# A change to a kernel

A Trainium2 kernel in raw Bass. Each change is traced through the code before it is run; then its result is given, and at the end why.

## The kernel

This version passes the check below. Parts that the changes do not touch are left out, as marked.

~~~python
import numpy as np
import concourse.bass as bass
from concourse import mybir
from contextlib import ExitStack
F32 = mybir.dt.float32
BF16 = mybir.dt.bfloat16
F32R = mybir.dt.float32r
F16 = mybir.dt.float16
I32 = mybir.dt.int32
U32 = mybir.dt.uint32
ALU = mybir.AluOpType
ACT = mybir.ActivationFunctionType
# ... lines 13 to 19 left out
D = 256
# ... lines 21 to 24 left out
LANES = 128
ET = -(-((EDGES + NB * (LANES - 1)) // LANES) // 4) * 4
AHEAD = 4
EXPERTS = 8
RELS = 8
# ... lines 30 to 46 left out
COLS = {"conv_bias": 3 * 3 * KD, "bn_gamma": 2 * KD, "bn_beta": 2 * KD, "moe0_ln_g": KD * (EXPERTS + 1),
# ... lines 48 to 50 left out
def col(k, name, first=0, count=1):
    at = sum(w for n, w in COLS.items() if list(COLS).index(n) < list(COLS).index(name))
    if isinstance(first, int):
        return k.col[:, at + first:at + first + count]
    return k.col[:, bass.ds(first + at, count)]
class Kernel:
    def __init__(self, nc, ins, out):
        self.nc, self.ins, self.out = nc, ins, out
# ... lines 59 to 63 left out
    def sem(self, name):
        self.layer_sems.append(self.nc.alloc_semaphore(name))
        return self.layer_sems[-1]
# ... lines 67 to 72 left out
        self.eng, self.sem, self.n = eng, sem, 0
# ... lines 74 to 77 left out
def open_slots(eng, *sems):
    for s in sems:
        eng.sem_inc(s, 1)
def tile_blocks(k, pe, i):
    word = pe.value_load(k.e_blk[0:1, bass.ds(i, 1)], min_val=0, max_val=8 ** 8 - 1)
    of = []
    for _ in range(8):
        of.append(k.nc.s_assert_within(word % 8, min_val=0, max_val=NB - 1, skip_runtime_bounds_check_because=(
            "every digit counts which of the blocks 1 to NB - 1 start at its tile or before it")))
# ... lines 87 to 92 left out
def mix_basis(k, v, basis, w, l, r, b):
    at = bass.ds(r * RELS + b, 1)
    to = w[:, :, bass.ds(r, 1), :] if not isinstance(r, int) else w[:, :, r:r + 1, :]
    base = basis[:, b:b + 1].rearrange("p o a n -> p a o n")
    if b == 0:
        return v.tensor_scalar(to, base, k.coeff[:, l, at], None, ALU.mult)
    return v.scalar_tensor_tensor(to, base, k.coeff[:, l, at], to, ALU.mult, ALU.add)
def edges(k):
    nc, P = k.nc, k.psum
    with ExitStack() as st:
# ... lines 103 to 128 left out
        rows = k.sem("edge_row_totals")
# ... lines 130 to 146 left out
        with nc.Block() as block:
# ... lines 148 to 164 left out
            def _(dve):
# ... lines 166 to 182 left out
                c(v.tensor_tensor(member[:, :, :], ge[:, 0:NB, :], ge[:, 1:NB + 1, :], ALU.subtract))
                for b in range(NB):
                    c(v.tensor_tensor_scan(count[:, b, :], ones[:, :], member[:, b, :], 0.0, ALU.mult, ALU.add))
                v.tensor_copy(tot[0:EP, 0, 0:NB], count[:, :, EC - 1]).then_inc(rows, 1)
# ... lines 187 to 266 left out
            def _(pool):
                pool.wait_ge(laned, 1)
                with pool.Fori(0, EC // 15) as i:
                    for g in range(3):
                        pool.wait_ge(lanes_used[g], i + 1)
                        nc.gpsimd.tensor_tensor(
                            hot[g][:, :, :], iota[0:EP, 0:LANES].unsqueeze(1).to_broadcast([EP, 5, LANES]),
                            lane[:, 0, bass.ds(i * 15 + g * 5, 5)].unsqueeze(2).to_broadcast([EP, 5, LANES]),
                            ALU.subtract).then_inc(lanes_far[g], 1)
                pool.wait_ge(unpacked, 1)
                with pool.Fori(0, ET // 8) as i:
                    for g in range(2):
                        pool.wait_ge(dhot_used[g], i + 1)
                        nc.gpsimd.tensor_tensor(
                            dhot[g][:, :, :], iota[:, 0:NP].unsqueeze(1).to_broadcast([LANES, 4, NP]),
                            k.e_ldst[:, bass.ds(i * 8 + g * 4, 4)].unsqueeze(2).to_broadcast([LANES, 4, NP]),
                            ALU.subtract).then_inc(dhot_far[g], 1)
# ... lines 284 to 298 left out
            def _(pe):
                t = nc.tensor
                open_slots(pe, *put_used, *lanes_used, *dhot_used, *shot_used)
                pe.wait_ge(rows, 1)
# ... lines 303 to 307 left out
                with pe.Fori(0, EC // 15) as i:
                    for n in range(15):
# ... lines 310 to 315 left out
                        if n % 5 == 4:
                            pe.wait_ge(put_used[s], i * 3 + n // 5 + 2)
                            pe.sem_inc(lanes_used[g], 1)
# ... lines 319 to 324 left out
                with pe.Fori(0, ET // 8) as i:
                    of = tile_blocks(k, pe, i * 2)
                    for n in range(8):
# ... lines 328 to 337 left out
                        if s == 3:
                            pe.wait_ge(shot_used[3], i * 2 + g + 2)
                            pe.sem_inc(dhot_used[g], 1)
# ... lines 341 to 359 left out
def normalize(k, name, x, xn, xT, rms=False, weight=None, pre=None):
    nc, P = k.nc, k.psum
    with ExitStack() as st:
# ... lines 363 to 370 left out
        with nc.Block() as block:
            @block.vector
            def _(dve):
                c, v = Chain(dve, step), nc.vector
                if pre is not None:
# ... lines 376 to 387 left out
                for b in range(NB):
# ... lines 389 to 391 left out
                    else:
                        v.tensor_scalar(xn[:, b, :], x[:, b, :], mv[:, b, 0:1], rs[:, 0, b:b + 1], ALU.subtract,
# ... lines 394 to 399 left out
            def _(act):
# ... lines 401 to 404 left out
                for m in range(KD):
                    scale = 1.0 if weight is None else weight[:, m:m + 1]
# ... lines 407 to 409 left out
def attention(k, name, qT, kT, v, vcols, oT, neg, times, meanwhile=None):
# ... lines 411 to 413 left out
    with ExitStack() as st:
# ... lines 415 to 426 left out
        with nc.Block() as block:
            @block.gpsimd
            def _(pool):
# ... lines 430 to 434 left out
                for d in range(NB):
# ... lines 436 to 440 left out
                    if meanwhile is not None:
# ... lines 442 to 444 left out
            def _(pe):
# ... lines 446 to 460 left out
                open_slots(pe, mixed[0])
# ... lines 462 to 483 left out
            def _(act):
# ... lines 485 to 489 left out
                open_slots(act, wT_ready)
# ... lines 491 to 500 left out
            def _(dve):
# ... lines 502 to 508 left out
                def add(block_, h, n):
                    s = h % 2
                    dve.wait_ge(mixed[s], n)
                    at = bass.ds(block_ * NP, NP) if not isinstance(block_, int) else \
                        slice(block_ * NP, block_ * NP + NP)
                    to = oT[s * HD:(s + 1) * HD, h // 2, at]
                    vec.tensor_tensor(to, P[s * HD:(s + 1) * HD, 6 + s, 0:NP], to, ALU.add).then_inc(taken[s], 1)
                vec.memset(wT[1][:, :, :], 0.0).then_inc(wT_cleared, 1)
                open_slots(dve, *taken)
# ... lines 518 to 540 left out
def conv_project(k, i, basis=None):
# ... lines 542 to 545 left out
    with nc.Block() as block:
# ... lines 547 to 568 left out
        def _(sp):
            sp.dma_start(k.brow[0:1, 0:D], k.ins["L0_gnn_bv"][i:i + 1]).then_inc(loaded, 16)
            if basis is not None:
# ... lines 572 to 584 left out
def batch_norm(k, i):
    nc, P = k.nc, k.psum
    name = f"bn{i}"
    with ExitStack() as st:
# ... lines 589 to 594 left out
        with nc.Block() as block:
            @block.vector
            def _(dve):
# ... lines 598 to 607 left out
                v.tensor_tensor(f[:, 3, :], col(k, "bn_beta", KD * i, KD), f[:, 3, :], ALU.subtract).then_inc(ready, 1)
# ... lines 609 to 661 left out
def add_to_x(k, name, what):
    done = k.sem(f"{name}_added")
    with k.nc.Block() as block:
        @block.vector
        def _(dve):
            k.nc.vector.tensor_tensor(k.x[:, :, :], k.x[:, :, :], what[:, :, :], ALU.add).then_inc(done, 1)
def softmax8(k, c, v, p, small, exp_to, exp_done, exp_wait):
# ... lines 669 to 671 left out
    v.tensor_tensor(p, p, wide(small[:, 0, :]), ALU.subtract).then_inc(exp_to, 1)
# ... lines 673 to 687 left out
def route(k, name, xT, tiles, router, bias, top, floor):
    nc, P = k.nc, k.psum
    with ExitStack() as st:
# ... lines 691 to 699 left out
        with nc.Block() as block:
            @block.sync
            def _(sp):
                if bias is not None:
                    sp.dma_start(brow[:, :], k.ins[bias].rearrange("(a n) -> a n", a=1)).then_inc(loaded, 16)
            @block.tensor
            def _(pe):
                t = nc.tensor
                if bias is not None:
                    pe.wait_ge(loaded, 16)
                for b in range(NB):
                    for kk in range(tiles):
                        m = t.matmul(P[0:NP, 0, b * EXPERTS:(b + 1) * EXPERTS], xT[:, kk, b * NP:(b + 1) * NP],
                                     col(k, router, kk * EXPERTS, EXPERTS), start=(kk == 0),
                                     stop=(kk == tiles - 1 and bias is None))
                    if bias is not None:
                        m = t.matmul(P[0:NP, 0, b * EXPERTS:(b + 1) * EXPERTS], k.ones[0:1, 0:NP], brow[:, :],
                                     start=False, stop=True)
                m.then_inc(logits, 1)
            @block.scalar
            def _(act):
                act.wait_ge(to_exp, 1)
                nc.scalar.activation(g[:, :, :], g[:, :, :], ACT.Exp).then_inc(exped, 1)
            @block.vector
            def _(dve):
                c, v = Chain(dve, step), nc.vector
                dve.wait_ge(logits, 1)
                c(v.tensor_copy(g[:, :, :], P[0:NP, 0, 0:NB * EXPERTS].rearrange("p (b e) -> p b e", b=NB)))
                softmax8(k, c, v, g[:, :, :], small, to_exp, exped, 1)
                rank8(k, c, v, g, rank[:, :, :], pair, tie)
                c(v.tensor_scalar(rank[:, :, :], rank[:, :, :], float(top), None, ALU.is_lt))
                c(v.tensor_tensor(g[:, :, :], g[:, :, :], rank[:, :, :], ALU.mult))
                if floor is not None:
                    c(v.tensor_reduce(small[:, 0, :], g[:, :, :], AX.X, ALU.add))
                    c(v.tensor_scalar(small[:, 0, :], small[:, 0, :], floor, None, ALU.add))
                    c(v.reciprocal(small[:, 1, :], small[:, 0, :]))
                    c(v.tensor_tensor(g[:, :, :], g[:, :, :],
                                      small[:, 1, :].unsqueeze(2).to_broadcast([NP, NB, EXPERTS]), ALU.mult))
    k.stack = k.all
def down(k, pe, hT, w, brow, tiles, rows, i, s, given, taken):
    P, t = k.psum, k.nc.tensor
    for b in range(NB):
        q = (NB * s + b) % 2
        pe.wait_ge(taken[q], i * NB + ((NB * s + b) // 2 + 1))
        for kk in range(tiles):
            m = t.matmul(P[0:NP, 6 + q, 0:D], hT[0:rows, kk, b * NP:(b + 1) * NP], w[0:rows, kk, :],
                         start=(kk == 0), stop=(brow is None and kk == tiles - 1))
        if brow is not None:
            m = t.matmul(P[0:NP, 6 + q, 0:D], k.ones[0:1, 0:NP], brow, start=False, stop=True)
        m.then_inc(given[q], 1)
def gather_outputs(k, dve, acc, i, s, given, taken):
    for b in range(NB):
        q = (NB * s + b) % 2
        dve.wait_ge(given[q], i * NB + (NB * s + b) // 2 + 1)
        k.nc.vector.scalar_tensor_tensor(acc[:, b, :], k.psum[0:NP, 6 + q, 0:D],
                                         k.gate[:, b, bass.ds(i * 2 + s, 1)], acc[:, b, :], ALU.mult,
                                         ALU.add).then_inc(taken[q], 1)
def cut(v, x, high, low, done):
    done(v.tensor_copy(high, x))
    return v.tensor_tensor(low, x, high.bitcast(F32), ALU.subtract)
def products3(t, to, w, x, start, stop):
    for n, (a, b) in enumerate(((0, 0), (1, 0), (0, 1))):
        last = t.matmul(to, w[a], x[b], start=start and n == 0, stop=stop and n == 2, skip_group_check=True)
    return last
def experts(k, name, pairs, tiles, rows, ring, w1_of, w2_of, acc, b2_of=None, b1=None, affine=None, gated=False):
    nc, P = k.nc, k.psum
# ... lines 766 to 771 stand in the diff
        raw1 = [k.sb(f"{name}_raw1_{s}", [128, NW, KD, HW]) for s in range(2)]
        raw2 = [k.sb(f"{name}_raw2_{s}", [rows, PT, D]) for s in range(2)]
        w1 = [k.sb(f"{name}_w1_{s}", [128, 2, NW, KD, rows], F32R) for s in range(ring)]
        w2 = [k.sb(f"{name}_w2_{s}", [rows, 2, D], F32R) for s in range(ring)]
        xs = 2 if affine else 1
        xe = [k.sb(f"{name}_x_{s}", [128, 2, KD, WC], F32R) for s in range(xs)]
        x = k.sb(f"{name}_x", [128, KD, NC]) if affine else k.xT
        g = [k.sb(f"{name}_g{s}", [rows, WC]) for s in range(2)]
        h = [k.sb(f"{name}_product{s}", [rows, WC]) for s in range(2)] if gated else None
        hT = [k.sb(f"{name}_hT{s}", [rows, 2, WC], F32R) for s in range(2)]
        zero = k.sb(f"{name}_zero", [1, 2 * D], F32R)
        one = k.sb(f"{name}_one", [1, NP], F32R)
        if b2_of is not None:
            b2raw = k.sb(f"{name}_b2raw", [1, 2 * D])
            b2 = k.sb(f"{name}_b2", [1, 2, 2 * D], F32R)
# ... lines 787 to 793 stand in the diff
        def nth(i, s, m, slots):
            return (i * 2 + s) * (tiles // slots) + m // slots
        def acc_of(b):
            return P[0:NP, 4 + b // 2, (b % 2) * D:(b % 2 + 1) * D]
# ... lines 798 to 820 stand in the diff
                        e, n = i * 2 + s, 0
                        def done(ins):
# ... lines 823 to 842 stand in the diff
            @block.tensor
            def _(pe):
                t = nc.tensor
                def down(m, ready):
                    pe.wait_ge(h_ready[m % 2], ready)
                    hidden, w = hT[m % 2], w2[m % ring]
                    for b in range(NB):
                        last = products3(t, acc_of(b), [hidden[:, n, b * NP:(b + 1) * NP] for n in range(2)],
                                         [w[:, n, :] for n in range(2)], False, False)
                    if m == tiles - 1:
                        for b in range(3):
                            last = t.matmul(P[0:NP, 4 + b, :], zero[:, 0:NP], zero[:, :], start=False, stop=True)
                    last.then_inc(step_done[m % ring], 1)
                open_slots(pe, *step_done[:ring - 1])
                pe.wait_ge(cleared, 1)
                for b in range(3):
                    t.matmul(P[0:NP, 4 + b, :], zero[:, 0:NP], zero[:, :], start=True, stop=False)
                if not affine:
                    pe.wait_ge(x_ready[0], 1)
                with pe.Fori(0, pairs) as i:
                    for s in range(2):
                        if affine:
                            pe.wait_ge(x_ready[s], i + 1)
                        xp = xe[s] if affine else xe[0]
                        for m in range(tiles):
                            q, c = m % U, m % ring
                            pe.wait_ge(w_ready[c], nth(i, s, m, ring) + 1)
                            for n in range(NW):
                                pe.wait_ge(up3_taken if n else up_taken[q], nth(i, s, m, U) + 1)
                                for a in range(2):
                                    for kk in range(KD):
                                        last = products3(
                                            t, P[0:rows, 2 * (n + q) + a, 0:WC // 2],
                                            [w1[c][:, r, n, kk, :] for r in range(2)],
                                            [xp[:, r, kk, a * WC // 2:(a + 1) * WC // 2] for r in range(2)],
                                            kk == 0, kk == KD - 1)
                                last.then_inc(up3_given if n else up_given[q], 1)
                            if m == 1:
                                pe.wait_ge(output_taken, i * 2 + s + 1)
                                for b in range(3):
                                    if b2_of is None:
                                        t.matmul(P[0:NP, 4 + b, :], zero[:, 0:NP], zero[:, :], start=True, stop=False)
                                    else:
                                        for r in range(2):
                                            t.matmul(P[0:NP, 4 + b, :], one[:, :], b2[:, r, :], start=(r == 0),
                                                     stop=False)
                            down((m - 1) % tiles, nth(i, s, m + 1, 2) + 1)
                down(tiles - 1, pairs * tiles + 1)
            @block.scalar
            def _(act):
                open_slots(act, *up_taken)
                with act.Fori(0, pairs) as i:
                    for s in range(2):
                        for m in range(tiles):
                            q = m % U
                            act.wait_ge(up_given[q], nth(i, s, m, U) + 1)
                            act.wait_ge(h_ready[m % 2], nth(i, s, m, 2) + 1)
                            nc.scalar.activation(g[m % 2][:, :].rearrange("p (a n) -> p a n", a=2),
                                                 P[0:rows, 2 * q:2 * q + 2, 0:WC // 2], ACT.Silu if gated else ACT.Gelu,
                                                 bias=0.0 if gated else b1(i * 2 + s, m)).then_inc(up_taken[q], 1)
            @block.vector
            def _(dve):
                v = nc.vector
                cuts = KD if affine else 0
                def done(ins, count):
                    ins.then_inc(high_part, 1)
                    dve.wait_ge(high_part, count)
                def make_x(e, slot, kk, count):
                    done(v.tensor_scalar(x[:, kk, :], k.xT[:, kk, :], col(k, affine[0], e + kk * (EXPERTS + 1)),
# ... lines 912 to 917 stand in the diff
                        last = v.scalar_tensor_tensor(acc[:, b, :], acc_of(b), column(b), acc[:, b, :], ALU.mult,
                                                      ALU.add)
                    last.then_inc(output_taken, 1)
                open_slots(dve, h_ready[0])
                if gated:
                    open_slots(dve, up3_taken)
                v.memset(acc[:, :, :], 0.0)
                v.tensor_copy(one[:, :], k.ones[0:1, 0:NP])
                for r in range(2):
                    v.tensor_copy(w2[ring - 1][:, r, :], k.zeros[0:rows, 0:D])
                    v.tensor_copy(hT[1][:, r, 0:WC // 2], k.zeros[0:rows, 0:WC // 2])
                    v.tensor_copy(hT[1][:, r, WC // 2:WC], k.zeros[0:rows, 0:WC // 2])
                    for xp in xe:
                        v.tensor_copy(xp[:, r, :, NC:WC], k.zeros[:, 0:KD * (WC - NC)].rearrange(
                            "p (a n) -> p a n", a=KD))
# ... lines 933 to 938 stand in the diff
                        last = make_x(0, 0, kk, 2 * kk + 2)
                    else:
                        last = cut(v, x[:, kk, :], xe[0][:, 0, kk, 0:NC], xe[0][:, 1, kk, 0:NC],
                                   lambda ins: done(ins, kk + 1))
                last.then_inc(x_ready[0], 1)
                with dve.Fori(0, pairs) as i:
                    for s in range(2):
                        n = 0
                        per = tiles + 2 * cuts
                        for m in range(tiles):
                            q = m % 2
                            dve.wait_ge(up_taken[m % U], nth(i, s, m, U) + 2)
                            dve.wait_ge(step_done[(m - 2) % ring], nth(i, s, m - 2, ring) + 2)
                            tile = g[q][:, :]
                            if gated:
                                dve.wait_ge(up3_given, nth(i, s, m, 1) + 1)
                                v.tensor_tensor(h[q][:, :].rearrange("p (a n) -> p a n", a=2), P[0:rows, 2:4, 0:WC // 2],
                                                tile.rearrange("p (a n) -> p a n", a=2), ALU.mult
                                                ).then_inc(up3_taken, 1)
                                dve.wait_ge(up3_taken, nth(i, s, m, 1) + 2)
                                tile = h[q][:, :]
                            n += 1
# ... lines 961 to 966 stand in the diff
                                n += 2
                                ins = make_x(i * 2 + s + 1, 1 - s, (m - 3) // 2, (i * 2 + s) * per + (ahead + n))
                                if m == 5:
                                    ins.then_inc(x_ready[1 - s], 1)
                read_output(2 * pairs, lambda b: k.gate[:, b, 2 * pairs - 1:2 * pairs])
    k.stack = k.all
def moe0(k):
    normalize(k, "ln_moe0", k.x, k.xn, k.xT)
    route(k, "moe0_route", k.xT, KD, "moe0_router", "L0_ffn_br", 2, 0.0)
    normalize(k, "ln_moe0_inner", k.xn, k.xn, k.xT)
    experts(k, "moe0", EXPERTS // 2, 8, 128, 4,
            lambda sp, e, n: k.ins["L0_ffn_W1"][bass.ds(e, 1)].rearrange("o (a p) n -> p (o a) n", p=128),
            lambda sp, e: k.ins["L0_ffn_W2"][bass.ds(e, 1)].rearrange("o (a p) n -> p (o a) n", p=128),
            k.o, lambda sp, e: k.ins["L0_ffn_b2"][bass.ds(e, 1), :],
            lambda e, m: col(k, "moe0_b1", e * 8 + m), ("moe0_ln_g", "moe0_ln_b"))
    add_to_x(k, "moe0", k.o)
def sage(k):
    nc, P = k.nc, k.psum
    normalize(k, "ln_sage", k.x, k.xn, k.xT)
    with ExitStack() as st:
        k.stack = st
        w = k.sb("sage_w", [128, 2, KD, D])
        brow = k.sb("sage_b", [1, D])
        aggT = k.sb("sage_aggT", [128, KD, NC])
        rdeg = k.sb("sage_rdeg", [NP, 2, NB])
        z = k.sb("sage_z", [NP, NB, D])
        loaded, agg, agg_ready, own, neigh, step = (k.sem(f"sage_{s}") for s in (
            "loaded", "agg", "agg_copied", "own_products", "neighbour_products", "step"))
        with nc.Block() as block:
            @block.sync
            def _(sp):
                for n, m in enumerate(("W_self", "W_neigh")):
                    sp.dma_start(w[:, n], k.ins[f"L1_gnn_{m}"].rearrange("(a p) n -> p a n", p=128)
                                 ).then_inc(loaded, 16)
                sp.dma_start(brow[:, :], k.ins["L1_gnn_b"].rearrange("(a n) -> a n", a=1)).then_inc(loaded, 16)
            @block.tensor
            def _(pe):
                t = nc.tensor
                for m in range(KD):
                    for a in range(2):
                        for j in range(NB):
                            ins = t.matmul(P[:, 2 * m + a, 0:HC], k.xn[:, j, m * 128:(m + 1) * 128],
                                           k.CT[:, j, a * HC:(a + 1) * HC], start=(j == 0), stop=(j == NB - 1))
                    ins.then_inc(agg, 1)
                pe.wait_ge(loaded, 16 * 3)
                for b in range(NB):
                    q = b % 2
                    if b >= 2:
                        pe.wait_ge(step, b - 1)
                    for kk in range(KD):
                        t.matmul(P[0:NP, 4 + q, 0:D], k.xT[:, kk, b * NP:(b + 1) * NP], w[:, 0, kk, :],
                                 start=(kk == 0), stop=False)
                    t.matmul(P[0:NP, 4 + q, 0:D], k.ones[0:1, 0:NP], brow[:, :], start=False,
                             stop=True).then_inc(own, 1)
                    pe.wait_ge(agg_ready, KD)
                    for kk in range(KD):
                        ins = t.matmul(P[0:NP, 6 + q, 0:D], aggT[:, kk, b * NP:(b + 1) * NP], w[:, 1, kk, :],
                                       start=(kk == 0), stop=(kk == KD - 1))
                    ins.then_inc(neigh, 1)
# ... lines 1026 to 1045 left out
def route_graph(k):
    nc, P = k.nc, k.psum
    CAPACITY = -(-NODES * 5 // (4 * EXPERTS))
    with ExitStack() as st:
# ... lines 1050 to 1064 left out
        with nc.Block() as block:
# ... lines 1066 to 1094 left out
            def _(dve):
# ... lines 1096 to 1118 left out
                v.tensor_tensor(val[:, 2:3], val[:, 1:2], val[:, 0:1], ALU.subtract).then_inc(to_exp, 1)
# ... lines 1120 to 1125 left out
def moe1(k):
# ... lines 1127 to 1132 left out
    experts(k, "moe1", 1, hidden, 128, 4,
# ... lines 1134 to 1158 left out
def gather_tiles(k, pool, index, idx, idx_ready, idx_seen, free, rows, table, gathered):
    with pool.Fori(0, ET // 8) as i:
        for g in range(2):
# ... lines 1162 to 1164 left out
            for s in range(4):
                pool.wait_ge(free[s], i * 2 + g + 1)
                pool.sem_inc(idx_seen, 1)
                nc.gpsimd.indirect_dma_start(
                    out=rows[s][:, :], out_offset=None, in_=table,
                    in_offset=bass.IndirectOffsetOnAxis(ap=idx[g][:, s:s + 1], axis=0)).then_inc(gathered[s], 16)
def rgcn_layer(k, l, w1):
    nc, P = k.nc, k.psum
    name = f"rgcn{l}"
    with ExitStack() as st:
        k.stack = st
        w = (k.rgcn_w0, w1)[l]
# ... lines 1177 to 1180 left out
        rows = [k.sb(f"{name}_rows{s}", [LANES, D]) for s in range(4)]
# ... lines 1182 to 1189 left out
        with nc.Block() as block:
# ... lines 1191 to 1200 left out
            def _(pool):
                pool.wait_ge(stored[0], 16 * 3)
                pool.wait_ge(stored[1], 16 * 2)
                gather_tiles(k, pool, k.e_row, idx, idx_ready, idx_seen, used, rows, k.table_rows, gathered)
            @block.vector
            def _(dve):
# ... lines 1207 to 1213 left out
                def onehots(i):
                    for s in range(4):
                        at = bass.ds(i * 4 + s, 1)
                        dve.wait_ge(used[s], i + 1)
                        v.tensor_scalar(hot[s][:, :], k.const[:, C_IOTA:C_IOTA + NP], k.e_ldst[:, at],
                                        k.e_w[:, at], ALU.is_equal, ALU.mult).then_inc(hot_ready[s], 1)
                beside = 4 * RELS if l == 0 else 0
                if l == 0:
                    dve.wait_ge(k.basis_loaded, BASIS_LOADS + 16 * RELS)
                    with dve.Fori(0, RELS) as r:
                        for q in range(4):
                            onehots(r * 4 + q)
                            for b in range(2 * q, 2 * q + 2):
                                mix_basis(k, v, basis, w1, 1, r, b).then_inc(mixed, 1)
# ... lines 1228 to 1238 left out
            def _(pe):
                t = nc.tensor
                open_slots(pe, *used)
# ... lines 1242 to 1252 left out
                with pe.Fori(0, ET // 4) as i:
                    of = tile_blocks(k, pe, i)
                    for s in range(4):
# ... lines 1256 to 1258 left out
                        t.matmul(k.psum_flat[0:NP, bass.ds(b * D + 4 * 512, D)], hot[s][:, :], rows[s][:, :],
# ... lines 1260 to 1277 left out
def rgcn(k):
    normalize(k, "ln_rgcn", k.x, k.xn, k.xT)
    with ExitStack() as st:
        k.stack = st
        w1 = k.sb("rgcn_w1", [128, KD, RELS, D])
        rgcn_layer(k, 0, w1)
        turn_o(k, "rgcn_mid", k.o)
        rgcn_layer(k, 1, w1)
    k.stack = k.all
def moe2_attention(k):
# ... lines 1288 to 1290 left out
    with ExitStack() as outer:
# ... lines 1292 to 1294 left out
        with ExitStack() as st:
# ... lines 1296 to 1302 left out
            with nc.Block() as block:
# ... lines 1304 to 1311 left out
                def _(pe):
                    t = nc.tensor
                    pe.wait_ge(loaded, 16 * 6)
                    for g in range(4):
                        at = 4 * (g % 2)
                        if g >= 2:
                            pe.wait_ge(raw_taken, g - 1)
                        for n in range(2):
                            for a in range(2):
                                for kk in range(KD):
                                    m = t.matmul(P[:, at + 2 * n + a, 0:HC],
# ... lines 1323 to 1326 left out
                    pe.wait_ge(raw_taken, 4)
                    for b in range(NB):
                        for kk in range(KD):
                            m = t.matmul(P[0:NP, b, 0:D // 2], k.xT[:, kk, b * NP:(b + 1) * NP], wv[:, kk, :],
                                         start=(kk == 0), stop=(kk == KD - 1))
                    m.then_inc(vs, 1)
                @block.vector
                def _(dve):
                    c, v = Chain(dve, step), nc.vector
                    iota = k.const[0:NP, C_IOTA:C_IOTA + NC]
                    c(v.memset(k.oT[:, :, :], 0.0))
                    c(v.memset(neg[:, NB, :], 0.0))
                    for b in range(NB):
                        c(v.tensor_scalar(causal[:, b, :], iota, k.const[0:NP, C_ROW + b:C_ROW + b + 1], None,
                                          ALU.is_le))
                        c(v.tensor_scalar(neg[:, b, :], iota, k.const[0:NP, C_ROW + b:C_ROW + b + 1], NEG,
                                          ALU.is_gt, ALU.mult))
                    dve.wait_ge(loaded, 16 * 6)
                    for g in range(4):
                        dve.wait_ge(raw, g + 1)
                        at = 4 * (g % 2)
                        for n in range(2):
                            c(v.tensor_tensor(part[:, n, :].rearrange("p (a n) -> p a n", a=2),
                                              P[:, at + 2 * n:at + 2 * n + 2, 0:HC],
                                              rope[:, n, :].rearrange("p (a n) -> p a n", a=2), ALU.mult))
                        to = (k.qT if g < 2 else k.kT)[:, g % 2, 0:NC]
                        c(v.tensor_tensor(to, part[:, 0, :], part[:, 1, :], ALU.add))
                        v.tensor_scalar(to, to, 1.0, None, ALU.mult).then_inc(raw_taken, 1)
                        dve.wait_ge(raw_taken, g + 1)
                    dve.wait_ge(vs, 1)
                    v.tensor_copy(k.v[:, :, 0:D // 2], P[0:NP, 0:NB, 0:D // 2])
        attention(k, "causal", k.qT, k.kT, k.v, [0, 0, 64, 64], k.oT_padded, neg, causal)
    with ExitStack() as st:
        k.stack = st
        wo = k.sb("wo", [128, KD, D])
        loaded, out = k.sem("wo_loaded"), k.sem("wo_products")
        with nc.Block() as block:
            @block.sync
            def _(sp):
                sp.dma_start(wo[:, :, :], k.ins["moe2_wo"].rearrange("(a p) n -> p a n", p=128)).then_inc(loaded, 16)
            @block.tensor
            def _(pe):
                pe.wait_ge(loaded, 16)
                for b in range(NB):
                    for kk in range(KD):
                        m = nc.tensor.matmul(P[0:NP, b, 0:D], k.oT[:, kk, b * NP:(b + 1) * NP], wo[:, kk, :],
                                             start=(kk == 0), stop=(kk == KD - 1))
                    m.then_inc(out, 1)
            @block.vector
            def _(dve):
                for b in range(NB):
                    dve.wait_ge(out, b + 1)
                    nc.vector.tensor_tensor(k.z[:, b, :], k.xn[:, b, :], P[0:NP, b, 0:D], ALU.add)
    k.stack = k.all
HID = int(8 / 3 * D)
HT = 6
HR = -(-HID // HT)
def moe2(k):
# ... lines 1385 to 1391 stand in the diff
            k.o, gated=True)
    add_to_x(k, "moe2_z", k.z)
    add_to_x(k, "moe2", k.o)
def edge_conv(k):
    nc, P = k.nc, k.psum
    normalize(k, "ln_edge", k.x, k.xn, k.xT)
    W = 2 * D
    with ExitStack() as st:
        k.stack = st
        own = k.sb("edge_own", [NP, 2, NB, W], F32R)
        ident = k.sb("edge_ident", [128, 128], F32R)
        sums = k.sb("edge_sums", [NP, NB, W])
        with ExitStack() as st2:
            k.stack = st2
            w1 = k.sb("edge_w1", [128, 4, W])
            brow = k.sb("edge_b1", [1, W])
            other = k.sb("edge_other", [NP, NB, W])
            whole_own = k.sb("edge_whole_own", [NP, W])
            loaded, products, copied, stored, taken, step = (k.sem(f"edge_node_{s}") for s in (
                "loaded", "products", "copied", "stored", "taken", "step"))
            with nc.Block() as block:
                @block.sync
                def _(sp):
                    sp.dma_start(w1[:, :, :], k.ins["L3_gnn_W1"].rearrange("(a p) n -> p a n", p=128)
                                 ).then_inc(loaded, 16)
                    sp.dma_start(brow[:, :], k.ins["L3_gnn_b1"].rearrange("(a n) -> a n", a=1)).then_inc(loaded, 16)
                    for b in range(NB):
                        sp.wait_ge(copied, b + 1)
                        sp.dma_start(k.node_tables[b * NP:(b + 1) * NP, :], other[:, b, :]).then_inc(stored, 16)
                    sp.wait_ge(stored, 16 * NB)
                @block.tensor
                def _(pe):
                    t = nc.tensor
                    pe.wait_ge(loaded, 32)
                    for b in range(NB):
                        q = 2 * (b % 2)
                        if b >= 2:
                            pe.wait_ge(taken, b - 1)
                        for kk in range(KD):
                            t.matmul(P[0:NP, q, :], k.xT[:, kk, b * NP:(b + 1) * NP], w1[:, KD + kk, :],
                                     start=(kk == 0), stop=(kk == KD - 1))
                        for kk in range(KD):
                            t.matmul(P[0:NP, q + 1, :], k.xT[:, kk, b * NP:(b + 1) * NP], w1[:, kk, :],
                                     start=(kk == 0), stop=False)
                        t.matmul(P[0:NP, q + 1, :], k.ones[0:1, 0:NP], brow[:, :], start=False,
                                 stop=True).then_inc(products, 1)
                @block.vector
                def _(dve):
                    c, v = Chain(dve, step), nc.vector
                    v.tensor_copy(ident[:, :], k.const[:, C_ID:C_ID + 128])
                    for b in range(NB):
                        q = 2 * (b % 2)
                        dve.wait_ge(products, b + 1)
                        v.tensor_copy(other[:, b, :], P[0:NP, q, :]).then_inc(copied, 1)
                        dve.wait_ge(copied, b + 1)
                        v.tensor_tensor(whole_own[:, :], P[0:NP, q + 1, :], other[:, b, :],
                                        ALU.subtract).then_inc(taken, 1)
                        dve.wait_ge(taken, b + 1)
                        c(v.tensor_copy(own[:, 0, b, :], whole_own[:, :]))
                        c(v.tensor_tensor(own[:, 1, b, :], whole_own[:, :], own[:, 0, b, :].bitcast(F32),
                                          ALU.subtract))
        with ExitStack() as st2:
# ... lines 1454 to 1459 left out
            idx_ready, idx_seen, whole, cleared = (k.sem(f"edge_{n}") for n in (
                "idx_ready", "idx_seen", "whole", "cleared"))
            idx = [k.sb(f"edge_idx{s}", [LANES, 4], U32) for s in range(2)]
            rows = [k.sb(f"edge_rows{s}", [LANES, W]) for s in range(4)]
# ... lines 1464 to 1470 left out
            with nc.Block() as block:
                @block.gpsimd
                def _(pool):
                    gather_tiles(k, pool, k.e_srci, idx, idx_ready, idx_seen, rows_free, rows, k.node_rows, gathered)
                @block.tensor
                def _(pe):
# ... lines 1477 to 1493 left out
                    open_slots(pe, *mine, *used)
# ... lines 1495 to 1517 left out
                def _(act):
# ... lines 1519 to 1525 left out
                    open_slots(act, *high_ready)
# ... lines 1527 to 1536 left out
                def _(dve):
                    v = nc.vector
                    def onehot(i, n):
                        s, m = eights(i, n)
                        dve.wait_ge(used[s], m + 1)
                        at = slice(n, n + 1) if isinstance(i, int) else bass.ds(i * 8 + n, 1)
                        v.tensor_scalar(hot[s][:, :], k.const[:, C_IOTA:C_IOTA + NP + 1], k.e_ldst[:, at], None,
                                        ALU.is_equal).then_inc(hot_ready[s], 1)
                    def split(q, count):
                        dve.wait_ge(high_ready[q], count)
                        v.scalar_tensor_tensor(low[q][:, :], pre[q][:, :], 0.0, high[q][:, :].bitcast(F32), ALU.max,
                                               ALU.subtract).then_inc(low_ready[q], 1)
                    open_slots(dve, *rows_free)
                    v.memset(pre[3][:, :], 0.0).then_inc(cleared, 1)
                    v.tensor_copy(high[3][:, :], k.zeros[:, 0:W]).then_inc(cleared, 1)
                    dve.wait_ge(cleared, 2)
                    for n in range(3):
                        onehot(0, n)
                    with dve.Fori(0, ET // 8) as i:
                        for n in range(8):
# ... lines 1557 to 1561 left out
                            v.tensor_tensor(pre[q][:, :], P[:, 6 + n % 2, :], rows[q][:, :],
# ... lines 1563 to 1567 left out
        with ExitStack() as st2:
            k.stack = st2
            w2 = k.sb("edge_w2", [128, 4, D])
            b2 = k.sb("edge_b2", [NP, D])
# ... lines 1572 to 1576 left out
            with nc.Block() as block:
                @block.sync
                def _(sp):
                    sp.dma_start(w2[:, :, :], k.ins["L3_gnn_W2"].rearrange("(a p) n -> p a n", p=128)
                                 ).then_inc(loaded, 16)
                    sp.dma_start(b2[:, :], k.ins["edge_b2"]).then_inc(loaded, 16)
                @block.tensor
                def _(pe):
# ... lines 1585 to 1592 left out
                    for b in range(NB):
                        for kk in range(4):
                            ins = t.matmul(P[0:NP, b, 0:D], sumsT[:, kk, b * NP:(b + 1) * NP], w2[:, kk, :],
# ... lines 1596 to 1605 left out
                def _(dve):
# ... lines 1607 to 1610 left out
                    for b in range(NB):
                        dve.wait_ge(out, b + 1)
                        c(v.scalar_tensor_tensor(y[:, b, :], b2[:, :], k.deg[:, b:b + 1], P[0:NP, b, 0:D], ALU.mult,
# ... lines 1614 to 1617 left out
def moe3(k):
    nc, P = k.nc, k.psum
    tiles = 8
    normalize(k, "ln_moe3", k.x, k.xn, k.xT)
    with ExitStack() as outer:
        k.stack = outer
        hT = k.sb("moe3_hT", [128, tiles, NC])
        with ExitStack() as st:
            k.stack = st
            w1 = k.sb("moe3_w1", [128, KD, tiles * 128])
            loaded = k.sem("moe3_w1_loaded")
            given, taken = ([k.sem(f"moe3_up_{n}{s}") for s in range(2)] for n in ("given", "taken"))
            with nc.Block() as block:
                @block.sync
                def _(sp):
                    sp.dma_start(w1[:, :, :], k.ins["L3_ffn_W1"].rearrange("(a p) n -> p a n", p=128)
                                 ).then_inc(loaded, 16)
                @block.tensor
                def _(pe):
                    pe.wait_ge(loaded, 16)
                    for m in range(tiles):
# ... lines 1639 to 1641 left out
                        for a in range(2):
                            for kk in range(KD):
                                ins = nc.tensor.matmul(P[:, 2 * q + a, 0:HC], w1[:, kk, m * 128:(m + 1) * 128],
# ... lines 1645 to 1648 left out
                def _(act):
                    for m in range(tiles):
# ... lines 1651 to 1654 left out
        route(k, "moe3_route", hT, tiles, "moe3_router", "L3_ffn_bg", 1, None)
        with ExitStack() as st:
            k.stack = st
            wd = [k.sb(f"moe3_wd{s}", [128, tiles, D]) for s in range(2)]
# ... lines 1659 to 1661 left out
            cleared = k.sem("moe3_cleared")
            with nc.Block() as block:
# ... lines 1664 to 1673 left out
                def _(pe):
                    open_slots(pe, *w_used)
                    with pe.Fori(0, EXPERTS // 2) as i:
                        for s in range(2):
                            pe.wait_ge(w_loaded[s], i * 32 + 32)
                            down(k, pe, hT, wd[s], bd[s][:, :], tiles, 128, i, s, given, taken)
# ... lines 1680 to 1682 left out
                def _(dve):
                    open_slots(dve, *taken)
                    nc.vector.memset(k.o[:, :, :], 0.0).then_inc(cleared, 1)
                    dve.wait_ge(cleared, 1)
# ... lines 1687 to 1691 left out
def store(k):
    done = k.sem("stored")
    with k.nc.Block() as block:
        @block.sync
        def _(sp):
            sp.dma_start(k.out.rearrange("(b p) d -> p b d", b=NB), k.x[:, :, :]).then_inc(done, 16)
            sp.wait_ge(done, 16)
STAGES = [edges, conv_layers, moe0, sage, moe1, rgcn, moe2, edge_conv, moe3, store]
def build(nc, ins, out, stages=None):
# ... lines 1701 to 1748 left out
def layout(i):
# ... lines 1750 to 1753 left out
    def tiles(v):
# ... lines 1755 to 1761 left out
    c = {"conv_bias": tiles(np.stack([i["L0_gnn_bq"], i["L0_gnn_bk"], i["L0_gnn_bs"]], 1)),
         "bn_gamma": tiles(i["L0_gnn_bn_gamma"]), "bn_beta": tiles(i["L0_gnn_bn_beta"]),
         "moe0_ln_g": padded(i["L0_ffn_ln_g"]), "moe0_ln_b": padded(i["L0_ffn_ln_b"]),
         "moe0_b1": tiles(i["L0_ffn_b1"]), "moe3_b1": tiles(i["L3_ffn_b1"]),
         "ln1_w": tiles(i["L2_ffn_ln1_w"]), "ln2_w": tiles(i["L2_ffn_ln2_w"]),
# ... lines 1767 to 1781 left out
    wide = lambda w: np.concatenate([w, np.zeros((EXPERTS, HT * HR - HID, D), np.float32)], 1)
# ... lines 1783 to 1802 left out
    ins = {n: nc.dram_tensor(f"in_{n}", a.shape, mybir.dt.from_np(a.dtype), kind="ExternalInput").ap()
           for n, a in arrays.items()}
# ... lines 1805 to 1808 left out
~~~

## The check

Each version is built for the chip and then run in the instruction-level simulator with its race detector on. The run must end, and the outputs must be finite and agree with the reference within bounds. A version can fail by a data race, a semaphore race, a deadlock, NaN or inf, wrong values, a read of memory that it has not written, or a refusal by the build. The simulator fills memory that was never written with NaN and refuses most reads of bytes that still belong to an earlier tile. The race detector takes semaphore waits and drains, with what follows from them, as order. Queue order serves between TensorE's matmuls and transposes, except in the row-tile case below; on another engine it does not order a compute instruction's write after an earlier compute instruction's read, whatever the distance. It also counts as data races, when nothing orders them, two engines on one PSUM bank and 32-partition quadrant, reads included; two matmuls from different row tiles of one tiling mode into one bank and quadrant; and two Pool instructions in which different Q7 cores both read or both write the same 16 partitions, the cores being counted from each operand's start partition. A wait on an engine's compute instruction covers its earlier compute instructions. Most reads of SBUF or PSUM bytes last written under another tensor's name are refused, padding included.

## Change 1, to the kernel above

~~~diff
--- before.py
+++ after.py
@@ -766,6 +766,9 @@
     NW = 2 if gated else 1
     U = 1 if gated else 2
     PT = tiles // 2
+    LEAD = ring - 2
+    biased = 2 if b2_of is not None else 0
+    piece_loads = [16 * (NW + 1 + biased), 16 * (NW + 1)]
     HW = PT * rows
     with ExitStack() as st:
         k.stack = st
@@ -787,7 +790,8 @@
         two = lambda n: [k.sem(f"{name}_{n}{s}") for s in range(2)]
         raw_loaded, raw_used, h_ready, x_ready = (two(n) for n in ("raw_loaded", "raw_used", "h_ready", "x_ready"))
         up_given, up_taken = ([k.sem(f"{name}_{n}{s}") for s in range(U)] for n in ("up_given", "up_taken"))
-        w_ready, step_done = ([k.sem(f"{name}_{n}{s}") for s in range(ring)] for n in ("w_ready", "step_done"))
+        w_high, w_ready, step_done = ([k.sem(f"{name}_{n}{s}") for s in range(ring)] for n in (
+            "w_high", "w_ready", "step_done"))
         weight_part, high_part, activated, up3_given, up3_taken, output_taken, cleared, waited = (k.sem(f"{name}_{n}") for n in (
             "weight_part", "high_part", "activated", "up3_given", "up3_taken", "output_taken", "cleared",
             "waited"))
@@ -798,23 +802,24 @@
         with nc.Block() as block:
             @block.sync
             def _(sp):
+                def load(e, p, n_before):
+                    sp.wait_ge(raw_used[p], n_before + 1)
+                    for n in range(NW):
+                        sp.dma_start(raw1[p][:, n], w1_of(sp, e, n)[:, :, p * HW:(p + 1) * HW]
+                                     ).then_inc(raw_loaded[p], 16)
+                    sp.dma_start(raw2[p][:, :, :], w2_of(sp, e)[:, p * PT:(p + 1) * PT, :]
+                                 ).then_inc(raw_loaded[p], 16)
+                    if biased and p == 0:
+                        for n in range(2):
+                            sp.dma_start(b2raw[:, n * D:(n + 1) * D], b2_of(sp, e)).then_inc(raw_loaded[p], 16)
                 with sp.Fori(0, pairs) as i:
                     for s in range(2):
-                        e = i * 2 + s
                         for p in range(2):
-                            sp.wait_ge(raw_used[p], e + 1)
-                            for n in range(NW):
-                                sp.dma_start(raw1[p][:, n], w1_of(sp, e, n)[:, :, p * HW:(p + 1) * HW]
-                                             ).then_inc(raw_loaded[p], 16)
-                            sp.dma_start(raw2[p][:, :, :], w2_of(sp, e)[:, p * PT:(p + 1) * PT, :]
-                                         ).then_inc(raw_loaded[p], 16)
-                            if b2_of is not None and p == 0:
-                                for n in range(2):
-                                    sp.dma_start(b2raw[:, n * D:(n + 1) * D], b2_of(sp, e)).then_inc(raw_loaded[p], 16)
+                            load(i * 2 + s, p, i * 2 + s)
+                load(0, 0, 2 * pairs)
             @block.gpsimd
             def _(pool):
                 v = nc.gpsimd
-                biased = 2 if b2_of is not None else 0
                 open_slots(pool, *raw_used)
                 with pool.Fori(0, pairs) as i:
                     for s in range(2):
@@ -823,20 +828,19 @@
                             nonlocal n
                             n += 1
                             ins.then_inc(weight_part, 1)
-                            pool.wait_ge(weight_part, e * (3 * tiles + biased) + n)
-                            pool.sem_inc(waited, 1)
+                            pool.wait_ge(weight_part, e * (tiles + biased) + n)
                         for m in range(tiles):
                             p, c = m // PT, m % ring
-                            pool.wait_ge(step_done[c], nth(i, s, m, ring) + 1)
-                            pool.wait_ge(raw_loaded[p], e * (16 * (NW + 1 + biased * (p == 0))) +
-                                         16 * (NW + 1 + biased * (p == 0)))
-                            pool.sem_inc(waited, 1)
+                            pool.wait_ge(w_high[c], nth(i, s, m, ring) + 1)
                             if m == 0 and biased:
+                                pool.sem_inc(waited, 1)
                                 done(v.tensor_copy(b2[:, 0, :], b2raw[:, :]))
                                 done(v.tensor_tensor(b2[:, 1, :], b2raw[:, :], b2[:, 0, :].bitcast(F32), ALU.subtract))
                             at = m % PT
-                            done(cut(v, raw1[p][:, :, :, at * rows:(at + 1) * rows], w1[c][:, 0], w1[c][:, 1], done))
-                            cut(v, raw2[p][:, at, :], w2[c][:, 0, :], w2[c][:, 1, :], done).then_inc(w_ready[c], 1)
+                            done(v.tensor_tensor(w1[c][:, 1], raw1[p][:, :, :, at * rows:(at + 1) * rows],
+                                                 w1[c][:, 0].bitcast(F32), ALU.subtract))
+                            v.tensor_tensor(w2[c][:, 1, :], raw2[p][:, at, :], w2[c][:, 0, :].bitcast(F32),
+                                            ALU.subtract).then_inc(w_ready[c], 1)
                             pool.wait_ge(w_ready[c], nth(i, s, m, ring) + 1)
                             if at == PT - 1:
                                 pool.sem_inc(raw_used[p], 1)
@@ -912,6 +916,11 @@
                                          col(k, affine[1], e + kk * (EXPERTS + 1)), ALU.mult, ALU.add), count - 1)
                     return cut(v, x[:, kk, :], xe[slot][:, 0, kk, 0:NC], xe[slot][:, 1, kk, 0:NC],
                                lambda ins: done(ins, count))
+                def high_weights(e, m):
+                    p, c, at = m // PT, m % ring, m % PT
+                    dve.wait_ge(raw_loaded[p], e * piece_loads[p] + piece_loads[p])
+                    v.tensor_copy(w1[c][:, 0], raw1[p][:, :, :, at * rows:(at + 1) * rows])
+                    v.tensor_copy(w2[c][:, 0, :], raw2[p][:, at, :]).then_inc(w_high[c], 1)
                 def read_output(e, column):
                     dve.wait_ge(step_done[ring - 1], e * (tiles // ring) + 1)
                     for b in range(NB):
@@ -933,6 +942,8 @@
                 v.tensor_copy(zero[:, :], k.zeros[0:1, :]).then_inc(cleared, 1)
                 dve.wait_ge(cleared, 1)
                 dve.sem_inc(h_ready[1], 1)
+                for m in range(LEAD):
+                    high_weights(0, m)
                 ahead = 2 * KD if affine else KD
                 for kk in range(KD):
                     if affine:
@@ -961,6 +972,8 @@
                             count = (i * 2 + s) * per + (ahead + n)
                             cut(v, tile, hT[q][:, 0, :], hT[q][:, 1, :],
                                 lambda ins: done(ins, count)).then_inc(h_ready[q], 1)
+                            far = m + LEAD
+                            high_weights(i * 2 + (s + far // tiles), far % tiles)
                             if m == 0:
                                 read_output(i * 2 + s, lambda b: k.gate_before[:, b, bass.ds(i * 2 + s, 1)])
                             if affine and m in (3, 5):
@@ -1385,7 +1398,7 @@
     moe2_attention(k)
     normalize(k, "rms2", k.z, k.xn, k.xT, rms=True, weight=col(k, "ln2_w", 0, KD))
     route(k, "moe2_route", k.xT, KD, "moe2_router", None, 2, 1e-9)
-    experts(k, "moe2", EXPERTS // 2, HT, HR, 3,
+    experts(k, "moe2", EXPERTS // 2, HT, HR, HT,
             lambda sp, e, n: k.ins[("moe2_w1", "moe2_w3")[n]][bass.ds(e, 1)].rearrange(
                 "o (a p) n -> p (o a) n", p=128),
             lambda sp, e: k.ins["moe2_w2"][bass.ds(e, 1)].rearrange("o (a p) n -> p (o a) n", p=HR),
~~~

### Trace

1. The hunks, in order.
 - Constants: `LEAD = ring - 2`, `biased`, and `piece_loads`, the raw_loaded total per piece.
 - Semaphores: a new list `w_high`, one per ring slot.
 - sync: the loads move into `load(e, p, n_before)`, and one trailing `load(0, 0, 2 * pairs)` is added.
 - gpsimd: the high copies and the waits on `step_done` and `raw_loaded` go. `w_high[c]` is waited on instead, and the `weight_part` factor becomes `tiles + biased`.
 - vector: `high_weights` is added, waiting on raw_loaded, writing `w1[c][:, 0]` and `w2[c][:, 0, :]`, and incrementing `w_high`.
 - vector prologue: `high_weights(0, m)` runs for m in range(LEAD).
 - vector loop: `high_weights` runs for `far = m + LEAD`.
 - moe2: the ring goes from 3 to HT = 6.

2. Shapes. moe0 has tiles 8, ring 4, PT 4, LEAD 2, NW 1, biased 2, so piece_loads = [64, 32]. moe2 has tiles 6, ring 6, PT 3, LEAD 4, NW 2, biased 0, so piece_loads = [48, 48]. The moe1 tile count `hidden` stands in lines left out.

3. Does piece_loads match the DMAs? In `load`, moe0 piece 0 issues one w1, one w2 and two b2 DMAs: 64. Piece 1 issues two: 32. moe2 issues two w1 and one w2 per piece: 48. `e * piece_loads[p] + piece_loads[p]` is the full total through expert e. DMAs for e+1 cannot fill the count early, because `sp.wait_ge(raw_used[p], n_before + 1)` holds them until Pool has consumed expert e. The counts are sound.

4. Is the slot free when DVE writes the high part? `far = m + ring - 2` lies in slot (m-2) % ring, and the same trip has already passed `dve.wait_ge(step_done[(m - 2) % ring], nth(i, s, m - 2, ring) + 2)`.
 - moe0, e=0: at m=0, slot 2 needs 0 - 1 + 2 = 1, which the opening gives. At m=1, slot 3 needs 1, from PE's initial `down(7)` on the zero weights. At m=2, slot 0 needs 2, from `down(0)` issued in PE's m=1.
 - moe2: at m=2, slot 0 needs e + 2, from the opening plus e + 1 downs.

 The up matmuls of tile m-2 precede its down on PE, and matmuls complete in program order by the Trainium skill's TensorE page. The increment therefore covers both w1 and w2 reads. The zeroed `w2[ring - 1]` is also read before its overwrite.

5. Is Pool's low write ordered after PE's reads without its own step_done wait? Pool waits on `w_high[c]` at nth + 1. DVE raises it only after its step_done wait, so the order follows transitively. The increment rides on the w2 copy, and a wait on an engine's instruction covers the earlier w1 copy. In the prologue, slots 0 to LEAD-1 are fresh. Only DVE increments `w_high`, so no other increment can meet the wait.

6. Pool counts: each tile has one `done` (the w1 subtraction), plus two for b2 at m=0. moe0 gives 8 + 2 = 10 per expert, matching `e * (tiles + biased) + n`. moe2 gives 6. PE waits on `w_ready`, which follows both low writes, and each of those follows the high copies.

7. b2 and b2raw: the read of b2raw follows w_high[0], and DVE had waited for all 64 counts of piece 0. b2 is overwritten for expert e after high_weights(e, 0), run at m=6 of e-1 behind step_done[0] >= 2e + 1. That is down(4), after the b2 matmuls of m=1. This is ordered.

8. Raw buffer reuse: `pool.sem_inc(raw_used[p], 1)` follows Pool's wait on w_ready for the last tile of the piece. Pool had passed every w_high of the piece, so DVE's reads are finished too before SP reloads.

9. Can the lookahead block in the middle of the loop? moe0, DVE m=6 of e wants piece 0 of e+1. That needs Pool past tile 3 of e, whose high part was issued at m=1. moe2, m=2 wants (e+1, tile 0), which needs Pool past tile 2 of e, issued before trip e's m=0. moe2, m=5 has far = 9 and wants (e+1, tile 3), which is `p = 3 // 3 = 1`. That needs raw_used[1] after tile 5 of e, whose high was issued at m=1. Pool's wait on w_high can be met each time, and SP then loads expert e+1. The middle trips progress.

10. The last trip of moe0: i=3, s=1, e=7. m=6 gives far 8, so (8, tile 0). m=7 gives far 9, so (8, tile 1). Both have p=0 and need raw_loaded[0] >= 8 * 64 + 64 = 576. The loop supplies 512 and `load(0, 0, 8)` supplies 64 more, its wait raw_used[0] >= 9 being met by the opening plus eight. This closes. Expert 0's data is a harmless stand-in, since its tiles are never multiplied.

11. The last trip of moe2: i=3, s=1, tiles 6, LEAD 4. m=2, 3 and 4 give far 6, 7 and 8, so tiles 0, 1 and 2 of e=8. All have p=0 and need 8 * 48 + 48 = 432, supplied by the trailing load. At m=5, far = 9 and `far // tiles` = 1, so e = 3 * 2 + 1 + 1 = 8. `far % tiles` = 3 and p = 3 // 3 = 1. The line `dve.wait_ge(raw_loaded[p], e * piece_loads[p] + piece_loads[p])` then asks raw_loaded[1] for 432.

12. Who supplies those 48? The loop loads piece 1 for experts 0 to 7: 8 * 48 = 384. After it stands only `load(0, 0, 2 * pairs)`, with p = 0. No other line increments raw_loaded[1]. The wait stays at 384 against 432 for ever. DVE never reaches `read_output(2 * pairs, ...)`, and the block cannot end.

13. Space for the moe2 ring: HID = 682 and HR = 114. A w1 slot is 2 * 2 * 2 * 114 * 4 = 3648 bytes and a w2 slot is 2048, so three more slots add 17088 bytes. The ring arrays become 34176, with raw1 10944 and raw2 6144. The persistent allocations are left out, so the total cannot be formed. moe0 holds raw and ring buffers of 32768 bytes, with the second xe, x, b2raw and b2 besides, which is of similar size, so a refusal is possible but not indicated.

14. Operand legality: the new DVE copies read fp32 SBUF and write F32R SBUF. Pool's subtractions use only SBUF operands, with `.bitcast(F32)` on the high part as before. Nothing touches PSUM. moe2's `w1_of` with the integer 0 goes through `bass.ds(e, 1)`. The moe1 lambdas are left out.

15. Weighing: ring order, raw reuse and the counts hold, and moe0 drains cleanly. In moe2 the lookahead of four tiles crosses from piece 0 into piece 1 after the last expert, while the trailing load covers piece 0 alone. This stop is certain on every schedule. A possible earlier failure is a space refusal, which the printed lines do not show. The forecast is a hang in moe2's experts.

Verdict before the run: it deadlocks (chance of passing: 3 in 100).

### Result

The version deadlocked.

~~~text
DeadlockException: Deadlock detected!
simulate(): machine quiescent with 7 timeline(s) still parked — deadlock:
  The program has branches, so an instruction said to be still to come may never run.
  Core 0: DVE is stuck at I-8979 (TensorCopy, kernel.py:922): moe2_raw_loaded1 (Sem146) is 384 and must be >= 432. Everything found on this core that adds to it has run; SP I-7853 (DMACopy, kernel.py:810) is the last in program order.
  Core 0: ACT is stuck at I-8995 (EventSemaphore): barrier_Pool_Activation_PE_DVE_SP_release (Sem97) is 0 and must be >= 1. PL I-9004 (EventSemaphore) would add 4, but comes 1 instruction after I-9003, where PL is stuck; 16 more instructions would add to it.
  Core 0: PE is stuck at I-8997 (EventSemaphore, just after kernel.py:858): barrier_Pool_Activation_PE_DVE_SP_release (Sem97) is 0 and must be >= 1. PL I-9004 (EventSemaphore) would add 4, but comes 1 instruction after I-9003, where PL is stuck; 16 more instructions would add to it.
  Core 0: SP is stuck at I-9001 (EventSemaphore, just after kernel.py:810): barrier_Pool_Activation_PE_DVE_SP_release (Sem97) is 0 and must be >= 1. PL I-9004 (EventSemaphore) would add 4, but comes 1 instruction after I-9003, where PL is stuck; 16 more instructions would add to it.
  Core 0: PL is stuck at I-9003 (EventSemaphore): barrier_Pool_Activation_PE_DVE_SP_gather (Sem96) is 3 and must be >= 4. DVE I-8998 (Drain, just before kernel.py:667) would add 1, but comes 10 instructions after I-8979, where DVE is stuck; 64 more instructions would add to it
~~~

## Trying a fix

Steps 11 and 12 found this fault. DVE's `moe2_raw_loaded1` is 384, eight experts of 48, against 432 for tile 3 of expert 8. The trailing `load(0, 0, 2 * pairs)` must cover each piece that LEAD tiles touch; the barrier waits are consequences.

~~~diff
--- before.py
+++ after.py
@@ -817,5 +817,6 @@
                         for p in range(2):
                             load(i * 2 + s, p, i * 2 + s)
-                load(0, 0, 2 * pairs)
+                for p in range(-(-LEAD // PT)):
+                    load(0, p, 2 * pairs)
             @block.gpsimd
             def _(pool):
~~~

For moe2, LEAD 4 over PT 3 gives two trailing loads; the second brings raw_loaded[1] to 432. Its wait for raw_used[1] at 9 is met by the opening and eight releases. For moe0 one load remains. DVE waits for both trailing pieces before the block ends. No buffer grows, and the failed run had already built. The remaining risk is a race or a wrong value that the stop hid, which the traced orders make unlikely. Chance of passing: 88 in 100.

The patched version passed the check.

The run confirms that moe2 ends with a trailing load of each piece and that the stages behind it pass; the patched version was not run on a chip. The patch cures the fault. The lead of four tiles, the ring of six and the split of the weight work all stay. In moe2 it adds one load of expert 0's piece 1, whose tile 3 DVE copies but PE never multiplies. The tile count of moe1 stands in lines left out, so its number of trailing loads cannot be counted here. The bound follows `LEAD` and `PT`, so no other printed place needs the same mend.

## Why change 1 failed

A semaphore wait needs instructions that bring its whole count; the rule comes from the code. A chip would hang too (not run): the Trainium skill's page on debugging hangs lists unsatisfiable semaphore waits as a usual cause. Before the change, Pool waited on `raw_loaded[p]` only for the expert of its own trip, whose two pieces the same SP loop loaded, so nothing was requested past the last expert.

The trace in hindsight. Steps 11 and 12 decided it, and the runs bear them out.

The first result settles step 13's space doubt, since the kernel was built and ran, and confirms that the earlier moe0 section drained as step 10 says. Step 13's "of similar size" rested on widths in left-out lines. Step 14 left moe1's lambdas open; the run got past moe1. The patched version's pass also clears the lines behind the stop, which the first run could not reach.

To carry over. When a consumer is made to run tiles ahead across a loop's end, list every tile and piece that the last trip requests and match each wait total against the trailing loads, separately for each caller's ring and tile count. Here one trailing piece sufficed for a lead of 2 in moe0 but not for a lead of 4 over pieces of 3 in moe2.
